# A change to a kernel

A Trainium2 kernel in raw Bass. Each change is traced through the code before it is run; then its result is given, and at the end why.

## The inputs

From the reference program:

~~~python
kernel_name = 'mk_gnn_resnorm_d1_gnn_r8_e929a3'
~~~

The reference program's inputs, by name, type and shape:

~~~text
x: float32 [12500, 64]
src: int32 [412500]
dst: int32 [412500]
edge_attr_18: float32 [412500, 18]
L0_gnn_qkv_w: float32 [64, 128]
L0_gnn_qkv_b: float32 [128]
L0_gnn_k_rpe_w: float32 [18, 32]
L0_gnn_k_rpe_b: float32 [32]
L0_gnn_q_rpe_w: float32 [18, 32]
L0_gnn_q_rpe_b: float32 [32]
L0_gnn_v_rpe_w: float32 [18, 64]
L0_gnn_v_rpe_b: float32 [64]
~~~

## The kernel

This version passes the check below. Parts that the changes do not touch are left out, as marked.

~~~python
import math
from contextlib import ExitStack
import numpy as np
import concourse.bass as bass
from concourse import mybir
F32 = mybir.dt.float32
BF16 = mybir.dt.bfloat16
I32 = mybir.dt.int32
ALU = mybir.AluOpType
ACT = mybir.ActivationFunctionType
AX = mybir.AxisListType
P = 128
N, E = 12500, 412500
DIM, H, D = 64, 4, 8
DH, VD = H * D, DIM // H
ATTR = 18
NB = math.ceil(N / P)
NN = NB * P
CT = 4
CE = CT * P
NS = 2
HALF = 2
NCH = math.ceil(E / (CE * NS * HALF)) * NS * HALF
EP = NCH * CE
NT = NCH * CT
SC = NCH // NS
TURNS = SC // HALF
TT = NS * HALF * CT
KV = DH + DIM
REC = KV + H
WP = 101
WG = NCH // WP
K_ROWS = CT * ATTR + 1
BIG = 1.0e30
S0 = 56
SP = 16
SUM = 8
RB = 4
GN = 14
SX = 16
RROWS = EP + S0 + SX
XG = 7
assert WP * WG == NCH and NCH % (NS * HALF) == 0 and NB % (2 * XG) == 0 and NT % (NS * 16) == 0 and NT // 32 % 2 == 1
def row_of(v):
    return v.rearrange("(a n) -> a n", a=1)
def gnn_kernel(nc, x, xT, src_lin, src_tiles, dst_lin, dst_tiles, attr, qkv_w, qkv_b, k_rpe_w, k_rpe_b,
               q_rpe_w, q_rpe_b, v_rpe_w, v_rpe_b, out):
    lo_dram = nc.dram_tensor("lo_dram", (NCH, CE), BF16, kind="Internal").ap()
    dl_dram = nc.dram_tensor("dl_dram", (NCH, CE), BF16, kind="Internal").ap()
    win_dram = nc.dram_tensor("win_dram", (NCH,), I32, kind="Internal").ap()
    over_dram = nc.dram_tensor("over_dram", (NCH,), F32, kind="Internal").ap()
    kv_dram = nc.dram_tensor("kv_dram", (NN, KV), F32, kind="Internal").ap()
    rec_dram = nc.dram_tensor("rec_dram", (RROWS, REC), F32, kind="Internal").ap()
    with ExitStack() as keep:
        def kept(name, shape, dt=F32):
            return keep.enter_context(nc.sbuf_tensor(name, shape, dt))
        T = dict(
# ... lines 58 to 70 left out
        T["lo_f"] = digits.enter_context(nc.sbuf_tensor("lo_f", [P, NT], F32))
        T["hi_f"] = digits.enter_context(nc.sbuf_tensor("hi_f", [P, NT], F32))
# ... lines 73 to 78 left out
def tables_stage(nc, T, xT, src_lin, src_tiles, dst_lin, qkv_w, qkv_b, k_rpe_w, k_rpe_b,
# ... lines 80 to 84 left out
    PER_TURN = 32
    GROUPS = ((0, 6), (6, 10), (16, 6), (22, 10))
    NG = len(GROUPS)
    COUNT_TURNS = NT // PER_TURN
    with ExitStack() as ctx:
        def sb(name, shape, dt=F32):
            return ctx.enter_context(nc.sbuf_tensor(name, shape, dt))
        def sem(name):
            return ctx.enter_context(nc.semaphore(name))
# ... lines 94 to 119 left out
        ps_hist = ctx.enter_context(nc.psum_tensor("ps_hist", [P, NS, 256], F32))
        ps_half = ctx.enter_context(nc.psum_tensor("ps_half", [P, 512], F32))
        ps_row = ctx.enter_context(nc.psum_tensor("ps_row", [P, 512], F32))
        ps_x = [ctx.enter_context(nc.psum_tensor(f"ps_x{i}", [P, 8, P], F32)) for i in range(2)]
# ... lines 124 to 142 left out
        def _(sp):
            sp.dma_start(src_i[:, :], src_tiles).then_inc(src_in, 16)
            sp.dma_start(srcl_i[:, :], src_lin.rearrange("(p t) -> p t", p=P)).then_inc(srcl_in, 16)
            sp.dma_start(dst_l[:, :, :], dst_lin.rearrange("(p g e) -> p g e", p=WP, g=WG)).then_inc(dst_in, 16)
            sp.dma_start(w_qkv[0:DIM, :], qkv_w).then_inc(w_in, 16)
            sp.dma_start(w_qkv[DIM:DIM + 1, :], row_of(qkv_b)).then_inc(w_in, 16)
            sp.wait_ge(w_zero, 1)
            for j in range(CT):
                for c, w, b in ((0, k_rpe_w, k_rpe_b), (DH, v_rpe_w, v_rpe_b), (KV, q_rpe_w, q_rpe_b)):
                    n = w.shape[1]
                    sp.dma_start(w_attr[ATTR * j:ATTR * (j + 1), j, c:c + n], w).then_inc(w_in, 16)
                    sp.dma_start(w_attr[K_ROWS - 1:K_ROWS, j, c:c + n], row_of(b)).then_inc(w_in, 16)
            sp.wait_ge(x_ones, 2)
            with sp.Fori(0, NB // (2 * XG)) as it:
                for i in range(2):
                    sp.wait_ge(x_done, 2 * it + i + 1)
                    sp.dma_start(xt[i][0:DIM, :], xT[:, bass.ds((2 * it + i) * XG * P, XG * P)]).then_inc(x_in[i], 16)
            sp.wait_ge(lo_made, 1)
            sp.dma_start(lo_dram.rearrange("c e -> (c e)").rearrange("(p t) -> p t", p=P), lo_lin[:, :]).then_inc(lo_out, 16)
            sp.wait_ge(loc_made, WG)
            sp.dma_start(dl_dram.rearrange("(p g) e -> p g e", p=WP), dst_loc[:, :, :]).then_inc(loc_out, 16)
            sp.wait_ge(win_made, 2)
            sp.dma_start(win_dram.rearrange("(p g) -> p g", p=WP), win_i[:, :]).then_inc(win_out, 16)
            sp.dma_start(over_dram.rearrange("(p g) -> p g", p=WP), over[:, :]).then_inc(win_out, 16)
            sp.wait_ge(win_out, 32)
            sp.dma_start(win_row[:, :], row_of(win_dram)).then_inc(win_in, 16)
            sp.dma_start(over_row[:, :], row_of(over_dram)).then_inc(win_in, 16)
            sp.wait_ge(kv_read, NB // XG)
            sp.dma_start(kv_dram.rearrange("(b p) f -> p b f", p=P), kvt[:, :, :]).then_inc(kv_out, 16)
            sp.wait_ge(kv_out, 16)
            sp.wait_ge(tail_zero, 1)
            sp.dma_start(rec_dram[EP:RROWS, :], tail[:, :]).then_inc(tail_out, 16)
            sp.wait_ge(tail_out, 16)
            sp.wait_ge(lo_out, 16)
            sp.wait_ge(loc_out, 16)
            sp.wait_ge(win_in, 32)
            sp.wait_ge(w_in, 16 * n_w)
        @block.gpsimd
        def _(pool):
            pool.iota(iota_i[:, :], pattern=[[1, P]], base=0, channel_multiplier=0).then_inc(iotas, 1)
            pool.iota(iota_pi[:, :], pattern=[[0, 1]], base=0, channel_multiplier=1).then_inc(iotas, 1)
            pool.memset(ident[:, :], 0.0).then_inc(diag, 1)
            pool.memset(later[:, :], 1.0).then_inc(diag, 1)
            pool.wait_ge(diag, 2)
            pool.affine_select(out=ident[:, :], in_=ident[:, :], compare_op=ALU.not_equal, fill=1.0,
                               base=0, pattern=[[-1, P]], channel_multiplier=1).then_inc(diag, 1)
            pool.affine_select(out=later[:, :], in_=later[:, :], compare_op=ALU.is_gt, fill=0.0,
                               base=0, pattern=[[1, P]], channel_multiplier=-1).then_inc(diag, 1)
            pool.wait_ge(diag, 4)
            pool.wait_ge(digits_made, 1)
            pool.wait_ge(half_made, 1)
            with pool.Fori(0, COUNT_TURNS) as it:
                for i in (1, 3):
                    first, n = GROUPS[i]
                    pool.wait_ge(hi_signs, NG * it + i + 1)
                    pool.tensor_tensor(above[i // 2][:, :, :],
                                       hi_f[:, bass.ds(PER_TURN * it + first, n)].unsqueeze(2).broadcast_to((P, n, NB + 1)),
                                       cols_half[:, :].unsqueeze(1).broadcast_to((P, n, NB + 1)),
                                       ALU.subtract).then_inc(subtracted, 1)
        @block.vector
        def _(dve):
            dve.memset(w_attr[:, :, :], 0.0).then_inc(w_zero, 1)
            dve.memset(xt[0][DIM:DIM + 1, :], 1.0).then_inc(x_ones, 1)
            dve.memset(xt[1][DIM:DIM + 1, :], 1.0).then_inc(x_ones, 1)
            dve.memset(tail[:, :], 0.0).then_inc(tail_zero, 1)
            dve.memset(ones[:, :], 1.0).then_inc(consts, 1)
# ... lines 209 to 214 left out
            def step(ins):
                nonlocal n
                n += 1
                ins.then_inc(steps, 1)
                dve.wait_ge(steps, n)
# ... lines 220 to 225 left out
            dve.wait_ge(consts, 5)
            dve.tensor_single_scalar(cols_half[:, :], iota_f[:, 0:NB + 1], -0.5, ALU.add).then_inc(half_made, 1)
            dve.wait_ge(srcl_in, 16)
            step(dve.tensor_single_scalar(dig_i[:, :], srcl_i[:, :], P - 1, ALU.bitwise_and))
# ... lines 230 to 236 left out
            for g in range(WG):
                dve.tensor_scalar(dst_loc[:, g, :], dst_l[:, g, :], win_f[:, g:g + 1], None,
                                  ALU.subtract).then_inc(loc_made, 1)
            with dve.Fori(0, COUNT_TURNS) as it:
                for i, (first, n_tiles) in enumerate(GROUPS):
# ... lines 242 to 268 left out
        def _(pe):
            pe.sem_inc(x_done, 2)
            pe.sem_inc(tallied, NG)
            pe.wait_ge(w_in, 16 * n_w)
            with pe.Fori(0, NB // (2 * XG)) as it:
                for i in range(2):
                    pe.wait_ge(x_in[i], 16 * it + 16)
                    pe.wait_ge(q_read, 2 * it + i + 1)
                    for b in range(XG):
                        last = nc.tensor.matmul(ps_x[i][:, b, :], xt[i][:, b * P:(b + 1) * P], w_qkv[:, :],
                                                start=True, stop=True)
                    last.then_inc(x_done, 1)
            pe.wait_ge(consts, 5)
            nc.tensor.matmul(ps_hist[:, :, 0:NB + 1], zeros[:, 0:P], zeros[:, :].rearrange("p (s b) -> p s b", s=NS),
                             start=True, stop=False, skip_group_check=True)
            def tally(it, streams):
                for i, (_, n_tiles) in enumerate(GROUPS):
                    pe.wait_ge(lo_rows, NG * it + i + 1)
                    pe.wait_ge(hi_signs, NG + NG * it + i + 1)
                    for k in range(n_tiles):
                        last = nc.tensor.matmul(ps_hist[:, streams[i], 0:NB + 1], h_lo[i][:, k, :], s_hi[i][:, k, :],
                                                start=False, stop=False, skip_group_check=True)
                    last.then_inc(tallied, 1)
            with pe.Fori(0, COUNT_TURNS // 2) as it:
                tally(it, (0, 0, 0, 0))
            tally(COUNT_TURNS // 2, (0, 0, 1, 1))
            with pe.Fori(COUNT_TURNS // 2 + 1, COUNT_TURNS) as it:
                tally(it, (1, 1, 1, 1))
            pe.wait_ge(sums_made, 1)
            pe.wait_ge(diag, 4)
            nc.tensor.matmul(ps_row[:, 0:1], later[:, :], incl[:, NB - 1:NB], start=True,
                             stop=True).then_inc(rows_summed, 1)
        @block.scalar
        def _(act):
            act.sem_inc(q_read, 2)
            act.sem_inc(hi_signs, NG)
            with act.Fori(0, NB // (2 * XG)) as it:
                for i in range(2):
                    act.wait_ge(x_done, 2 + 2 * it + i + 1)
                    act.activation(kvt[:, bass.ds((2 * it + i) * XG, XG), :], ps_x[i][:, 0:XG, DH:DH + KV], ACT.Copy).then_inc(kv_read, 1)
                    act.activation(q_tab[:, bass.ds((2 * it + i) * XG, XG), :], ps_x[i][:, 0:XG, 0:DH], ACT.Copy,
                                   scale=float(D) ** -0.5).then_inc(q_read, 1)
            act.wait_ge(half_made, 1)
            act.wait_ge(digits_made, 1)
            act.activation(ps_half[:, 0:NB + 1], cols_half[:, :], ACT.Copy).then_inc(half_copied, 1)
            act.wait_ge(half_copied, 1)
            with act.Fori(0, COUNT_TURNS) as it:
                for i, (first, n_tiles) in enumerate(GROUPS):
                    act.wait_ge(tallied, NG * it + i + 1)
                    if i % 2:
                        act.wait_ge(subtracted, 2 * it + i // 2 + 1)
                        last = act.activation(s_hi[i][:, :, :], above[i // 2][:, :, :], ACT.Sign)
                    else:
                        for k in range(n_tiles):
                            last = act.activation(s_hi[i][:, k, :], ps_half[:, 0:NB + 1], ACT.Sign, scale=-1.0,
                                                  bias=hi_f[:, bass.ds(PER_TURN * it + first + k, 1)])
                    last.then_inc(hi_signs, 1)
def sort_stage(nc, T, attr, dst_tiles, lo_dram, dl_dram, kv_dram, rec_dram):
    iota_row, iota_f, iota_p, ident, later = (T[k] for k in ("iota_row", "iota_f", "iota_p", "ident", "later"))
    lo_f, hi_f, base, w_attr, win_row, flag = (T[k] for k in ("lo_f", "hi_f", "base", "w_attr", "win_row", "flag"))
    UNITS = [(u, s) for u in range(HALF) for s in range(NS)]
    with ExitStack() as ctx:
        def sb(name, shape, dt=F32):
            return ctx.enter_context(nc.sbuf_tensor(name, shape, dt))
        def sem(name):
            return ctx.enter_context(nc.semaphore(name))
        NU = len(UNITS)
# ... lines 336 to 355 left out
        def pb(name, shape):
            return ctx.enter_context(nc.psum_tensor(name, shape, F32))
# ... lines 358 to 378 left out
        LOADS = {False: 16 * 4, True: 16 * 2}
        def unit_chunk(it, u, s):
            return s * SC + it * HALF + u
        def turns(eng, turn):
            with eng.Fori(0, TURNS - 1) as it:
                turn(it, False)
            turn(TURNS - 1, True)
        def load_loop(sp, general):
            with sp.Fori(0, TURNS) as it:
                for c, (u, s) in enumerate(UNITS):
                    chunk = unit_chunk(it, u, s)
                    sp.wait_ge(feats, NU * it + c + 1)
                    sp.dma_start(at[c][0:K_ROWS - 1, :],
                                 attr[bass.ds(chunk, 1), :, :].rearrange("a k e -> (a k) e")).then_inc(loaded[c], 16)
                    sp.dma_start(lo_b[c][:, :], spread(lo_dram, chunk)).then_inc(loaded[c], 16)
                    if not general:
                        sp.dma_start(dst_b[c][:, :], spread(dl_dram, chunk)).then_inc(loaded[c], 16)
                        w = sp.value_load(win_row[0:1, bass.ds(chunk, 1)], min_val=0, max_val=NN - P)
                        sp.dma_start(kvw[c][:, :], kv_dram[bass.ds(w, P), :]).then_inc(loaded[c], 16)
        def send_loop(pool, general):
            def turn(it, first):
                for u in range(HALF):
                    for c in range(NS * u, NS * u + NS):
                        if general:
                            pool.wait_ge(dst_x_made, NU * it + c + 1)
                            pool.sem_inc(chunks_sent, 1)
                            for j in range(CT):
                                pool.indirect_dma_start(kvg[c][:, j, :], None, kv_dram,
                                                        bass.IndirectOffsetOnAxis(dst_x[c][:, j:j + 1], 0)).then_inc(kv_got[c], 16)
                    for c in range(NS * u, NS * u + NS):
                        pool.wait_ge(recs_made, NS + NU * it + c + 1)
# ... lines 410 to 412 left out
                        for j in range(CT):
                            pool.indirect_dma_start(rec_dram[:, :], bass.IndirectOffsetOnAxis(place_i[c][:, j:j + 1], 0),
                                                    recs[c][:, j, :], None).then_inc(scattered[c], 16)
                        if c:
                            pool.wait_ge(scattered[c - 1], 16 * CT * it + 16 * CT)
                            pool.sem_inc(units_free, 1)
                        elif not first:
                            pool.wait_ge(scattered[NU - 1], 16 * CT * it)
                            pool.sem_inc(units_free, 1)
            pool.sem_inc(units_free, NU)
            turn(0, True)
            with pool.Fori(1, TURNS) as it:
                turn(it, False)
            pool.wait_ge(scattered[NU - 1], 16 * CT * TURNS)
        def vector_loop(dve, general):
            def columns(it, u, s):
                c = NS * u + s
                half = HALF * it + u
                dve.wait_ge(loaded[c], LOADS[general] * it + LOADS[general])
                if not (isinstance(half, int) and half == 0):
                    dve.wait_ge(counted[s], 1 + CT * (half - 1))
                dve.tensor_scalar(lo_hotT[c][:, :], lo_b[c][:, :], iota_p[:, 0:1], None, ALU.is_equal).then_inc(lo_hotT_made, 1)
                dve.wait_ge(feats, NU * it + c + 1)
                if general:
                    dve.tensor_copy(dst_x[c][:, :], dst_i[:, bass.ds(unit_chunk(it, u, s) * CT, CT)]).then_inc(dst_x_made, 1)
                else:
                    dve.tensor_scalar(dst_hotT[c][:, :], dst_b[c][:, :], iota_p[:, 0:1], None,
                                      ALU.is_equal).then_inc(dst_hotT_made, 1)
            def rows(it, u, s):
                c = NS * u + s
                t = unit_chunk(it, u, s) * CT
                dve.tensor_tensor(lo_hot[c][:, :, :], iota_row[:, :].unsqueeze(1).broadcast_to((P, CT, P)),
                                  lo_f[:, bass.ds(t, CT)].unsqueeze(2).broadcast_to((P, CT, P)), ALU.is_equal)
                dve.tensor_tensor(hi_hot[c][:, :, :], iota_row[:, 0:NB].unsqueeze(1).broadcast_to((P, CT, NB)),
                                  hi_f[:, bass.ds(t, CT)].unsqueeze(2).broadcast_to((P, CT, NB)),
                                  ALU.is_equal).then_inc(hots_made, 1)
            def turn(it, last):
                for u in range(HALF):
                    half = HALF * it + u
                    def pick(m):
                        dve.wait_ge(looked, CT * half + m + 1)
                        for s in range(NS):
                            c = NS * u + s
                            dve.tensor_tensor_reduce(
                                out=picked[m % 2][s][:, :], in0=hi_hot[c][:, m, :],
                                in1=ps_look[m % 2][:, P * s:P * s + NB], scale=1.0, scalar=0.0, op0=ALU.mult,
                                op1=ALU.add, accum_out=place[c][:, m:m + 1]).then_inc(placed, 1)
                    nit, nu = (it, u + 1) if u + 1 < HALF else (it + 1, 0)
                    if not (last and nu == 0):
                        columns(nit, nu, 0)
                        pick(0)
                        columns(nit, nu, 1)
                        pick(1)
                        rows(nit, nu, 0)
                        pick(2)
                        rows(nit, nu, 1)
                    else:
                        for m in range(CT - 1):
                            pick(m)
                    for s in range(NS):
                        c = NS * u + s
                        dve.wait_ge(kv_copied, NU * it + c + 1)
                        dve.tensor_tensor(qk[s][:, :, :], ps_feat[s][:, :, KV:KV + DH], recs[c][:, :, 0:DH],
                                          ALU.mult).then_inc(dotted, 1)
                    pick(3)
                    for s in range(NS):
                        c = NS * u + s
                        dve.wait_ge(dotted, NU * it + c + 1)
                        dve.tensor_reduce(recs[c][:, :, KV:REC], qk[s][:, :, :].rearrange("p j (h d) -> p j h d", h=H),
                                          AX.X, ALU.add).then_inc(recs_made, 1)
                    for s in range(NS):
                        c = NS * u + s
# ... lines 485 to 487 left out
            for s in range(NS):
                columns(0, 0, s)
                rows(0, 0, s)
            turns(dve, turn)
        def tensor_loop(pe, general):
            def match(it, u, m):
                half = HALF * it + u
                for s in range(NS):
                    pe.wait_ge(lo_hotT_made, NS * half + s + 1)
                if m or not isinstance(half, int) or half:
                    pe.wait_ge(masked, CT * half + m)
                nc.tensor.matmul(ps_eq[m % 2][:, 0:NS * P], ident_b[:, :], not_later[:, :, :], start=True, stop=False)
                for s in range(NS):
                    eT = lo_hotT[NS * u + s][:, P * m:P * (m + 1)]
                    last = nc.tensor.matmul(ps_eq[m % 2][:, P * s:P * (s + 1)], eT, eT, start=False, stop=(s == NS - 1))
                last.then_inc(matched, 1)
            def turn(it, last_turn):
                for u in range(HALF):
                    half = HALF * it + u
                    def attributes(s):
                        c = NS * u + s
                        pe.wait_ge(loaded[c], LOADS[general] * it + LOADS[general])
                        pe.wait_ge(recs_made, NS * half + s + 1)
                        nc.tensor.matmul(ps_feat[s][:, :, :], at[c][:, :], w_attr[:, :, :], start=True, stop=False)
                    def at_dst(s):
                        c = NS * u + s
                        if general:
                            pe.wait_ge(kv_got[c], 16 * CT * it + 16 * CT)
                        else:
                            pe.wait_ge(dst_hotT_made, NU * it + c + 1)
                        for j in range(CT):
                            hotT = ident[:, :] if general else dst_hotT[c][:, P * j:P * (j + 1)]
                            kv = kvg[c][:, j, :] if general else kvw[c][:, :]
                            last = nc.tensor.matmul(ps_feat[s][:, j, 0:KV], hotT, kv, start=False, stop=(j == CT - 1))
                        last.then_inc(feats, 1)
# ... lines 523 to 538 left out
                    for m in range(CT):
                        if m + 1 < CT:
                            match(it, u, m + 1)
                        elif not (last_turn and nu == 0):
                            match(nit, nu, 0)
                        look(m)
# ... lines 545 to 547 left out
            match(0, 0, 0)
            turns(pe, turn)
        def scalar_loop(act, general):
            def earlier(half, m):
                act.wait_ge(matched, CT * half + m + 1)
                act.activation(same[m % 2][:, :, :], ps_eq[m % 2][:, 0:NS * P].rearrange("p (s e) -> p s e", s=NS),
                               ACT.Relu).then_inc(masked, 1)
            def turn(it, last):
                for u in range(HALF):
                    half = HALF * it + u
                    for m in range(CT):
                        if m + 1 < CT:
                            earlier(half, m + 1)
                        elif not (last and u == HALF - 1):
                            earlier(half + 1, 0)
                        for s in range(NS):
                            act.wait_ge(counted[s], 1 + CT * half + m + 1)
                            act.activation(free_rec[s][:, :], ps_cnt[s][:, 0:NB], ACT.Copy).then_inc(next_ready[s], 1)
                        if 1 <= m <= NS:
                            s = m - 1
                            c = NS * u + s
                            act.wait_ge(feats, NU + NU * it + c + 1)
                            act.wait_ge(units_free, NU * it + c + 1)
                            act.activation(recs[c][:, :, 0:KV], ps_feat[s][:, :, 0:KV], ACT.Copy).then_inc(kv_copied, 1)
            earlier(0, 0)
            turns(act, turn)
        def both_ways(eng, loop):
            general = eng.value_load(flag[0:1, 0:1], min_val=0, max_val=1)
            with eng.If(general < 1):
                loop(eng, False)
            with eng.Else():
                loop(eng, True)
        block = ctx.enter_context(nc.Block())
        @block.sync
        def _(sp):
            sp.dma_start(dst_i[:, :], dst_tiles).then_inc(dst_in, 16)
            sp.wait_ge(ones_set, NU)
            both_ways(sp, load_loop)
        @block.gpsimd
        def _(pool):
            both_ways(pool, send_loop)
        @block.vector
        def _(dve):
            for s in range(NS):
                dve.tensor_single_scalar(not_later[:, s, :], later[:, :], -1.0, ALU.add).then_inc(consts, 1)
            dve.tensor_copy(ident_b[:, :], ident[:, :]).then_inc(consts, 1)
            for c in range(NU):
                dve.memset(at[c][:, :], 1.0).then_inc(ones_set, 1)
            dve.sem_inc(placed, 2 * NS)
            dve.sem_inc(recs_made, NS)
            dve.wait_ge(dst_in, 16)
            both_ways(dve, vector_loop)
        @block.tensor
        def _(pe):
            for s in range(NS):
                pe.sem_inc(counted[s], 1)
            pe.sem_inc(feats, NU)
            pe.wait_ge(consts, NS + 1)
            for s in range(NS):
                nc.tensor.matmul(ps_cnt[s][:, 0:NB], ident[:, :], base[:, s, :], start=True, stop=False,
                                 skip_group_check=True)
            both_ways(pe, tensor_loop)
        @block.scalar
        def _(act):
            act.sem_inc(masked, 1)
            for s in range(NS):
                act.activation(free_rec[s][:, :], base[:, s, :], ACT.Copy).then_inc(next_ready[s], 1)
            both_ways(act, scalar_loop)
def spread(table, chunk):
    return table[bass.ds(chunk, 1), :].partition_broadcast(P).rearrange("p a e -> p (a e)")
def attend_stage(nc, T, x, rec_dram, out):
    iota_f, ident, q_tab, base, deg = (T[k] for k in ("iota_f", "ident", "q_tab", "base", "deg"))
    with ExitStack() as ctx:
        def sb(name, shape, dt=F32):
            return ctx.enter_context(nc.sbuf_tensor(name, shape, dt))
        def sem(name):
            return ctx.enter_context(nc.semaphore(name))
        more_dram = nc.dram_tensor("more_dram", (NB,), I32, kind="Internal").ap()
        start_i = sb("start_i", [P, NB], I32)
        most = sb("most", [NB, 1])
        more_i = sb("more_i", [NB, 1], I32)
        more = sb("more", [1, NB], I32)
        next_x = sb("next_x", [P, NB])
        left = sb("left", [P, NB])
        y = sb("y", [P, NB, DIM])
        sq = sb("sq", [P, GN, DIM])
        idx = [sb(f"idx{i}", [P, 1], I32) for i in range(RB)]
        rec = [sb(f"rec{i}", [P, S0, REC]) for i in range(RB)]
        neg = [sb(f"neg{i}", [P, H]) for i in range(RB)]
        den = [sb(f"den{i}", [P, H]) for i in range(RB)]
        qk = [sb(f"qk_s{i}", [P, S0, DH]) for i in range(2)]
        lg = [sb(f"lg{i}", [P, H, S0]) for i in range(2)]
        prob = [sb(f"prob{i}", [P, H, S0]) for i in range(2)]
        msg = [sb(f"msg{i}", [P, S0, DIM]) for i in range(2)]
        past = [sb(f"past{i}", [P, S0]) for i in range(2)]
        acc = [sb(f"acc{i}", [P, DIM]) for i in range(2)]
        idx_x = sb("idx_x", [P, 1], I32)
        rec_x = sb("rec_x", [P, SX, REC])
        qk_x = sb("qk_x", [P, SX, DH])
        lg_x = sb("lg_x", [P, H, SX])
        past_x = sb("past_x", [P, SX])
        prob_x = sb("prob_x", [P, H, SX])
        msg_x = sb("msg_x", [P, SX, DIM])
        neg_x, fall, fall_e, den_x = (sb(k, [P, H]) for k in ("neg_x", "fall", "fall_e", "den_x"))
        acc_x = sb("acc_x", [P, DIM])
        mean = sb("mean", [P, NB])
        rstd = sb("rstd", [P, NB])
        eps = sb("eps", [P, 1])
        ps_deg = ctx.enter_context(nc.psum_tensor("ps_deg", [NB, 512], F32))
        ps_sum = [ctx.enter_context(nc.psum_tensor(f"ps_sum{i}", [P, SUM, DIM], F32)) for i in range(2)]
        x_in, deg_up, more_made, more_out, more_in = (sem(n) for n in ("xs_in", "deg_up", "more_made", "more_out", "more_in"))
        ends, eps_set, rooted, normed, y_out = sem("ends"), sem("eps_set"), sem("rooted"), sem("normed"), sem("y_out")
        rec_in = [sem(f"rec_in{i}") for i in range(RB)]
        idx_made, qk_made, dotted_all, with_edge, with_past, topped, maxed, expd, dve_spent, pool_spent, summed = (
            sem(n) for n in ("idx_made", "qk_made", "dotted_all", "with_edge", "with_past", "topped", "maxed", "expd",
                             "dve_spent", "pool_spent", "summed"))
        past_made, whole, den_safe, den_inv, scaled, added = (
            sem(n) for n in ("past_made", "whole", "den_safe", "den_inv", "scaled", "added"))
        xi_made, xr_in, x_maxed, x_expd, x_steps = (sem(n) for n in ("xi_made", "xr_in", "x_maxed", "x_expd", "x_steps"))
        gathers = sem("gathers")
        MORE = 16
        BEFORE_NORM = 6
        def steps(eng, step):
            for b in range(2):
                step(b, b, 0)
            with eng.Fori(0, (NB - 2 - RB) // RB) as it:
                for j in range(RB):
                    step(RB * it + 2 + j, 2 + j, it)
            for b in range(NB - RB, NB):
                step(b, b, 0)
        def is_last(b, n):
            return isinstance(b, int) and b >= NB - n
        def is_first(b, n):
            return isinstance(b, int) and b < n
        def by_head(t):
            return t.rearrange("p (h d) -> p h d", h=H)
        def further(eng, b, passes, one):
            m = eng.value_load(more[0:1, bass.ds(b, 1)], min_val=0, max_val=EP)
            with eng.If(m > 0):
                with eng.Fori(0, m):
                    one(eng.snap(passes))
                    eng.reg_add(passes, passes, 1)
        def count(eng, name):
            passes = eng.alloc_register(name)
            eng.reg_mov(passes, 0)
            return passes
        block = ctx.enter_context(nc.Block())
        @block.sync
        def _(sp):
            sp.dma_start(y[:, :, :], x.rearrange("(b p) f -> p b f", p=P)).then_inc(x_in, 16)
            sp.wait_ge(more_made, 1)
            sp.dma_start(more_dram.rearrange("(b a) -> b a", a=1), more_i[:, :]).then_inc(more_out, 16)
            sp.wait_ge(more_out, 16)
            sp.dma_start(more[:, :], row_of(more_dram)).then_inc(more_in, 16)
            full = N // P
            for g in range(NB // GN):
                sp.wait_ge(normed, g + 1)
                b0, b1 = g * GN, min((g + 1) * GN, full)
                sp.dma_start(out[b0 * P:b1 * P, :].rearrange("(b p) f -> p b f", p=P), y[:, b0:b1, :]).then_inc(y_out, 16)
            sp.dma_start(out[full * P:N, :], y[0:N - full * P, full, :]).then_inc(y_out, 16)
            sp.wait_ge(y_out, 16 * (NB // GN + 1))
        @block.gpsimd
        def _(pool):
            def gather(r, b):
                pool.indirect_dma_start(rec[r][:, :, :].rearrange("p s f -> p (s f)"), None, rec_dram[:, :],
                                        bass.IndirectOffsetOnAxis(idx[r][:, 0:1], 0)).then_inc(rec_in[r], 16)
            def products(r, b, turn):
                pool.wait_ge(rec_in[r], 16 * turn + 16)
                pool.tensor_tensor(qk[r % 2][:, :, :], rec[r][:, :, 0:DH],
                                   q_tab[:, bass.ds(b, 1), :].broadcast_to((P, S0, DH)), ALU.mult).then_inc(qk_made, 1)
            def step(b, j, turn):
                r = j % RB
                pool.wait_ge(expd, b + 1)
                if not is_first(b, 2):
                    pool.wait_ge(summed, b - 1)
                products_of_values(pool, rec[r], prob[r % 2], msg[r % 2], S0 - SP, S0).then_inc(pool_spent, 1)
                if not is_last(b, 2):
                    pool.wait_ge(maxed, b + 1)
                    products((j + 2) % RB, b + 2, turn + (j + 2) // RB)
                if not is_first(b, 2):
                    further(pool, b - 2, passes, gather_more)
                if not is_last(b, RB):
                    pool.wait_ge(idx_made, b + RB + 1)
                    pool.wait_ge(dve_spent, b + 1)
                    pool.wait_ge(pool_spent, b + 1)
                    pool.sem_inc(gathers, 1)
                    gather(r, b + RB)
            def gather_more(done):
                pool.wait_ge(xi_made, done + 1)
                pool.sem_inc(gathers, 1)
                pool.indirect_dma_start(rec_x[:, :, :].rearrange("p s f -> p (s f)"), None, rec_dram[:, :],
                                        bass.IndirectOffsetOnAxis(idx_x[:, 0:1], 0)).then_inc(xr_in, 16)
            for b in range(RB):
                pool.wait_ge(idx_made, b + 1)
                gather(b, b)
            products(0, 0, 0)
            products(1, 1, 0)
            pool.wait_ge(more_in, 16)
            passes = count(pool, "pool_passes")
            steps(pool, step)
            for b in range(NB - 2, NB):
                further(pool, b, passes, gather_more)
        @block.tensor
        def _(pe):
            nc.tensor.transpose(ps_deg[:, 0:P], deg[:, :], ident[:, :]).then_inc(deg_up, 1)
            def step(b, j, turn):
                i = j % 2
                pe.wait_ge(dve_spent, b + 1)
                pe.wait_ge(pool_spent, b + 1)
                for k in range(0, S0, SUM):
                    last = nc.tensor.matmul(ps_sum[i][:, :, :], ident[:, :], msg[i][:, k:k + SUM, :], start=(k == 0),
                                            stop=(k + SUM == S0))
                last.then_inc(summed, 1)
            steps(pe, step)
        @block.vector
        def _(dve):
            n = 0
            def end(ins):
                nonlocal n
                n += 1
                ins.then_inc(ends, 1)
                dve.wait_ge(ends, n)
            dve.memset(eps[:, :], 1e-5).then_inc(eps_set, 1)
            end(dve.tensor_copy(start_i[:, :], base[:, 0, :]))
            for b in range(RB):
                dve.tensor_copy(idx[b][:, :], start_i[:, b:b + 1]).then_inc(idx_made, 1)
            dve.wait_ge(deg_up, 1)
            end(dve.reduce_max(most[:, :], ps_deg[:, 0:P], AX.X))
            end(dve.tensor_scalar(most[:, :], most[:, :], float(SX - 1 - S0), 0.0, ALU.add, ALU.max))
            end(dve.tensor_copy(more_i[:, :], most[:, :]))
            dve.tensor_single_scalar(more_i[:, :], more_i[:, :], int(math.log2(SX)), ALU.arith_shift_right).then_inc(more_made, 1)
            end(dve.tensor_single_scalar(left[:, :], deg[:, :], -float(S0), ALU.add))
            end(dve.tensor_scalar(next_x[:, :], base[:, 0, :], float(S0), float(EP), ALU.add, ALU.min))
            dve.wait_ge(x_in, 16)
            def logit_ops(b, j):
                r, i = j % RB, j % 2
                by_slot = lg[i][:, :, :].rearrange("p h s -> p s h")
                def dot():
                    dve.tensor_scalar(past[i][:, :], iota_f[:, 0:S0], deg[:, bass.ds(b, 1)], -BIG, ALU.is_ge,
                                      ALU.mult).then_inc(past_made, 1)
                    dve.wait_ge(qk_made, b + 1)
                    dve.tensor_reduce(by_slot, qk[i][:, :, :].rearrange("p s (h d) -> p s h d", h=H), AX.X,
                                      ALU.add).then_inc(dotted_all, 1)
                def edge():
                    dve.wait_ge(dotted_all, b + 1)
                    dve.tensor_tensor(by_slot, by_slot, rec[r][:, :, KV:REC], ALU.add).then_inc(with_edge, 1)
                def beyond():
                    dve.wait_ge(with_edge, b + 1)
                    dve.wait_ge(past_made, b + 1)
                    dve.tensor_tensor(lg[i][:, :, :], lg[i][:, :, :], past[i][:, :].unsqueeze(1).broadcast_to((P, H, S0)),
                                      ALU.add).then_inc(with_past, 1)
                def top():
                    dve.wait_ge(with_past, b + 1)
                    dve.tensor_reduce(neg[r][:, :], lg[i][:, :, :], AX.X, ALU.max, negate=True).then_inc(topped, 1)
                def bound():
                    dve.wait_ge(topped, b + 1)
                    dve.tensor_single_scalar(neg[r][:, :], neg[r][:, :], BIG / 2, ALU.min).then_inc(maxed, 1)
                return dot, edge, beyond, top, bound
            def sum_ops(b, j):
                r, i = j % RB, j % 2
                row = y[:, bass.ds(b, 1), :].rearrange("p a f -> p (a f)")
                def gather_sums():
                    dve.wait_ge(summed, b + 1)
                    dve.tensor_reduce(acc[i][:, :], ps_sum[i][:, :, :].rearrange("p s f -> p f s"), AX.X,
                                      ALU.add).then_inc(whole, 1)
                def more_and_safe():
                    further(dve, b, passes, lambda done: one_more(b, r, i, done))
                    dve.tensor_single_scalar(den[r][:, :], den[r][:, :], 1e-16, ALU.add).then_inc(den_safe, 1)
                def invert():
                    dve.wait_ge(den_safe, b + 1)
                    dve.reciprocal(den[r][:, :], den[r][:, :]).then_inc(den_inv, 1)
                def scale():
                    dve.wait_ge(den_inv, b + 1)
                    dve.wait_ge(whole, b + 1)
                    dve.tensor_tensor(by_head(acc[i][:, :]), by_head(acc[i][:, :]),
                                      den[r][:, :].unsqueeze(2).broadcast_to((P, H, VD)), ALU.mult).then_inc(scaled, 1)
                def add():
                    dve.wait_ge(scaled, b + 1)
                    dve.tensor_tensor(row, acc[i][:, :], row, ALU.add).then_inc(added, 1)
                return gather_sums, more_and_safe, invert, scale, add
            def one_more(b, r, i, done):
                kx = 0
                def chain(ins):
                    nonlocal kx
                    kx += 1
                    ins.then_inc(x_steps, 1)
                    dve.wait_ge(x_steps, MORE * done + kx)
                at_b = bass.ds(b, 1)
                by_slot = lg_x[:, :, :].rearrange("p h s -> p s h")
                dve.wait_ge(whole, b + 1)
                dve.tensor_copy(idx_x[:, :], next_x[:, at_b]).then_inc(xi_made, 1)
                chain(dve.tensor_scalar(past_x[:, :], iota_f[:, 0:SX], left[:, at_b], -BIG, ALU.is_ge, ALU.mult))
                chain(dve.tensor_scalar(next_x[:, at_b], next_x[:, at_b], float(SX), float(EP), ALU.add, ALU.min))
                chain(dve.tensor_single_scalar(left[:, at_b], left[:, at_b], -float(SX), ALU.add))
                dve.wait_ge(xr_in, 16 * done + 16)
                chain(dve.tensor_tensor(qk_x[:, :, :], rec_x[:, :, 0:DH], q_tab[:, at_b, :].broadcast_to((P, SX, DH)), ALU.mult))
                chain(dve.tensor_reduce(by_slot, qk_x[:, :, :].rearrange("p s (h d) -> p s h d", h=H), AX.X, ALU.add))
                chain(dve.tensor_tensor(by_slot, by_slot, rec_x[:, :, KV:REC], ALU.add))
                chain(dve.tensor_tensor(lg_x[:, :, :], lg_x[:, :, :], past_x[:, :].unsqueeze(1).broadcast_to((P, H, SX)), ALU.add))
                chain(dve.tensor_reduce(neg_x[:, :], lg_x[:, :, :], AX.X, ALU.max, negate=True))
                chain(dve.tensor_tensor(neg_x[:, :], neg_x[:, :], neg[r][:, :], ALU.min))
                dve.tensor_tensor(fall[:, :], neg_x[:, :], neg[r][:, :], ALU.subtract).then_inc(x_maxed, 1)
                dve.wait_ge(x_maxed, done + 1)
                chain(dve.tensor_copy(neg[r][:, :], neg_x[:, :]))
                dve.wait_ge(x_expd, done + 1)
                chain(dve.tensor_tensor(den[r][:, :], den[r][:, :], fall_e[:, :], ALU.mult))
                chain(dve.tensor_tensor(den[r][:, :], den[r][:, :], den_x[:, :], ALU.add))
                chain(dve.tensor_tensor(by_head(acc[i][:, :]), by_head(acc[i][:, :]),
                                        fall_e[:, :].unsqueeze(2).broadcast_to((P, H, VD)), ALU.mult))
                chain(products_of_values(dve, rec_x, prob_x, msg_x, 0, SX))
                chain(dve.tensor_reduce(acc_x[:, :], msg_x[:, :, :].rearrange("p s f -> p f s"), AX.X, ALU.add))
                chain(dve.tensor_tensor(acc[i][:, :], acc[i][:, :], acc_x[:, :], ALU.add))
                assert kx == MORE, kx
            def step(b, j, turn):
                r, i = j % RB, j % 2
                nothing = (lambda: None,) * 5
                dot, edge, beyond, top, bound = nothing if is_last(b, 1) else logit_ops(b + 1, j + 1)
                gather_sums, more_and_safe, invert, scale, add = nothing if is_first(b, 2) else sum_ops(b - 2, j - 2)
                half = (S0 - SP) // 2
                gather_sums()
                dot()
                more_and_safe()
                dve.wait_ge(expd, b + 1)
                products_of_values(dve, rec[r], prob[i], msg[i], 0, half)
                edge()
                invert()
                products_of_values(dve, rec[r], prob[i], msg[i], half, S0 - SP).then_inc(dve_spent, 1)
                beyond()
                scale()
                if not is_last(b, RB):
                    dve.tensor_copy(idx[r][:, :], start_i[:, bass.ds(b + RB, 1)]).then_inc(idx_made, 1)
                top()
                add()
                bound()
            dve.wait_ge(more_in, 16)
            passes = count(dve, "dve_passes")
            for op in logit_ops(0, 0):
                op()
            steps(dve, step)
            for b in range(NB - 2, NB):
                for op in sum_ops(b, b):
                    op()
            dve.wait_ge(added, NB)
            for g in range(NB // GN):
                rows = y[:, g * GN:(g + 1) * GN, :]
                m, v = mean[:, g * GN:(g + 1) * GN], rstd[:, g * GN:(g + 1) * GN]
                end(dve.tensor_reduce(m, rows, AX.X, ALU.add))
                end(dve.tensor_single_scalar(m, m, 1.0 / DIM, ALU.mult))
                end(dve.tensor_tensor(rows, rows, m.unsqueeze(2).broadcast_to((P, GN, DIM)), ALU.subtract))
                end(dve.tensor_tensor(sq[:, :, :], rows, rows, ALU.mult))
                end(dve.tensor_reduce(v, sq[:, :, :], AX.X, ALU.add))
            dve.wait_ge(rooted, 1)
            end(dve.reciprocal(rstd[:, :], rstd[:, :]))
            for g in range(NB // GN):
                rows = y[:, g * GN:(g + 1) * GN, :]
                dve.tensor_tensor(rows, rows, rstd[:, g * GN:(g + 1) * GN].unsqueeze(2).broadcast_to((P, GN, DIM)),
                                  ALU.mult).then_inc(normed, 1)
            assert n == BEFORE_NORM + 5 * (NB // GN) + 1, n
        @block.scalar
        def _(act):
            def exps(p, logits, negated, total, done):
                for h in range(H):
                    last = act.activation(p[:, h, :], logits[:, h, :], ACT.Exp, bias=negated[:, h:h + 1],
                                          accum_out=total[:, h:h + 1])
                last.then_inc(done, 1)
            def softmax(b, j):
                act.wait_ge(maxed, b + 1)
                exps(prob[j % 2], lg[j % 2], neg[j % RB], den[j % RB], expd)
            def one_more(done):
                act.wait_ge(x_maxed, done + 1)
                act.activation(fall_e[:, :], fall[:, :], ACT.Exp)
                exps(prob_x, lg_x, neg_x, den_x, x_expd)
            def step(b, j, turn):
                if not is_first(b, 2):
                    further(act, b - 2, passes, one_more)
                if not is_last(b, 1):
                    softmax(b + 1, j + 1)
            act.wait_ge(more_in, 16)
            passes = count(act, "act_passes")
            softmax(0, 0)
            steps(act, step)
            for b in range(NB - 2, NB):
                further(act, b, passes, one_more)
            act.wait_ge(eps_set, 1)
            act.wait_ge(ends, BEFORE_NORM + 5 * (NB // GN))
            act.activation(rstd[:, :], rstd[:, :], ACT.Sqrt, bias=eps[:, 0:1], scale=1.0 / DIM).then_inc(rooted, 1)
def products_of_values(eng, rec, prob, msg, s0, s1):
    return eng.tensor_tensor(
        msg[:, s0:s1, :].rearrange("p s (h d) -> p s h d", h=H),
        rec[:, s0:s1, DH:KV].rearrange("p s (h d) -> p s h d", h=H),
        prob[:, :, s0:s1].rearrange("p h s -> p s h").unsqueeze(3).broadcast_to((P, s1 - s0, H, VD)), ALU.mult)
def kernel(x, src, dst, edge_attr_18, L0_gnn_qkv_w, L0_gnn_qkv_b, L0_gnn_k_rpe_w, L0_gnn_k_rpe_b,
           L0_gnn_q_rpe_w, L0_gnn_q_rpe_b, L0_gnn_v_rpe_w, L0_gnn_v_rpe_b):
    import concourse.bacc as bacc
    from concourse.bass_utils import run_bass_kernel_spmd
    x, src, dst, attr = (np.asarray(a) for a in (x, src, dst, edge_attr_18))
    pad = (N + np.arange(EP - E) % (NN - N)).astype(np.int32)
    src = np.concatenate([src, pad])
    dst = np.concatenate([dst, pad])
    attr = np.concatenate([attr, np.zeros((EP - E, ATTR), attr.dtype)])
    x = np.concatenate([x, np.zeros((NN - N, DIM), x.dtype)])
    arrays = {
        "x": x,
        "xT": np.ascontiguousarray(x.T),
        "src_lin": src,
        "src_tiles": np.ascontiguousarray(src.reshape(NT, P).T),
        "dst_lin": dst,
        "dst_tiles": np.ascontiguousarray(dst.reshape(NT, P).T),
        "attr": np.ascontiguousarray(attr.reshape(NCH, CT, P, ATTR).transpose(0, 1, 3, 2)).reshape(NCH, CT * ATTR, P),
        "qkv_w": L0_gnn_qkv_w, "qkv_b": L0_gnn_qkv_b, "k_rpe_w": L0_gnn_k_rpe_w, "k_rpe_b": L0_gnn_k_rpe_b,
        "q_rpe_w": L0_gnn_q_rpe_w, "q_rpe_b": L0_gnn_q_rpe_b, "v_rpe_w": L0_gnn_v_rpe_w, "v_rpe_b": L0_gnn_v_rpe_b,
    }
    nc = bacc.Bacc("TRN2", target_bir_lowering=False, num_devices=1)
    feed, args = {}, []
    for name, a in arrays.items():
        a = np.ascontiguousarray(a)
        feed[f"in_{name}"] = a
        args.append(nc.dram_tensor(f"in_{name}", a.shape, mybir.dt.from_np(a.dtype), kind="ExternalInput").ap())
    args.append(nc.dram_tensor("out_y", (N, DIM), F32, kind="ExternalOutput").ap())
    gnn_kernel(nc, *args)
    r = run_bass_kernel_spmd(nc, [feed], core_ids=[0])
    return r.results[0]["out_y"]
~~~

## The check

Each version is built for the chip and then run in the instruction-level simulator with its race detector on. The run must end, and the outputs must be finite and agree with the reference within bounds. A version can fail by a data race, a semaphore race, a deadlock, NaN or inf, wrong values, a read of memory that it has not written, or a refusal by the build. The simulator fills memory that was never written with NaN and refuses most reads of bytes that still belong to an earlier tile.

## Change 1, to the kernel above

~~~diff
--- before.py
+++ after.py
@@ -717,13 +717,13 @@
                                    q_tab[:, bass.ds(b, 1), :].broadcast_to((P, S0, DH)), ALU.mult).then_inc(qk_made, 1)
             def step(b, j, turn):
                 r = j % RB
+                if not is_last(b, 2):
+                    pool.wait_ge(dotted_all, b + 1)
+                    products((j + 2) % RB, b + 2, turn + (j + 2) // RB)
                 pool.wait_ge(expd, b + 1)
                 if not is_first(b, 2):
                     pool.wait_ge(summed, b - 1)
                 products_of_values(pool, rec[r], prob[r % 2], msg[r % 2], S0 - SP, S0).then_inc(pool_spent, 1)
-                if not is_last(b, 2):
-                    pool.wait_ge(maxed, b + 1)
-                    products((j + 2) % RB, b + 2, turn + (j + 2) // RB)
                 if not is_first(b, 2):
                     further(pool, b - 2, passes, gather_more)
                 if not is_last(b, RB):
~~~

### Trace

1. The diff has two hunks, both in the gpsimd `step` of `attend_stage`.
   - Added at the top of the step: `pool.wait_ge(dotted_all, b + 1)` and `products((j + 2) % RB, b + 2, ...)`. It touches `qk[b % 2]`, `rec[(b + 2) % RB]`, `q_tab`, `rec_in` and `qk_made`.
   - Removed after the `products_of_values` call: the same `products` call and its `pool.wait_ge(maxed, b + 1)`. The product for b+2 now precedes the pool's waits on `expd` and `summed`, and also its value product for b.

2. Is the overwrite of `qk[b % 2]` safe under the weaker wait? Its last reader is `dve.tensor_reduce(by_slot, qk[i]...).then_inc(dotted_all, 1)`. dot(b) is increment b+1. At b=0 the wait is 1, met by dot(0), and qk[0] is free. At b=1 the wait is 2, met by dot(1) in the vector step 0. At b=50 it is 51. Only the vector engine increments `dotted_all`, one dot at a time, so the read of qk is ordered before the write.

3. Is `rec[(b + 2) % RB]` filled in time? `products` waits `rec_in[r] >= 16 * turn + 16`. In the loop j runs 2..5, so `(j + 2) // RB` is 1 and the turn is it+1, matching block 4·it+4 and later. gather(b+2) is issued in pool step b-2, or in the prologue for blocks 0 to 3. For b=95 the product is for 97; steps 96 and 97 skip it. The indices hold.

4. Can the new wait deadlock? dot(b) runs in vector step b-1 and needs `qk_made >= b + 1`, supplied by pool step b-2 or the prologue. Ahead of it, `gather_sums` needs `summed >= b - 2`, which pool steps up to b-3 have fed. The old `expd` wait already implied dot(b), so no cycle appears.

5. What did the old place of the product order besides qk? The pool formerly ran values(b) and then products(b+2), so `qk_made >= b + 3` came after values(b). values(b) reads `prob[r % 2]`, that is `prob[b % 2]`, slots 40 to 55. ACT's `softmax(b + 2)` rewrites the whole of that buffer through `exps(prob[j % 2], ...)`. Its only wait is `act.wait_ge(maxed, b + 1)` with its own block number, so `maxed >= b + 3` here.

6. With b=0: softmax(2) is in ACT step 1 and waits `maxed >= 3`. That is bound(2) in vector step 1, behind dot(2), which waits `qk_made >= 3`. The third increment is products(2) in pool step 0, now ahead of values(0). So this chain no longer includes values(0), which reads `prob[0]` and increments `pool_spent` to 1.

7. Does another path carry values(b) to softmax(b+2)? Vector step b+1 runs `gather_sums` for b-1, waiting `summed >= b`; the tensor step b-1 waits `pool_spent >= b`, covering values(b-1) only. At b=0 there is no such call at all. `expd >= b + 2` comes from softmax(b+1), whose chain reaches products(b+1) in pool step b-1, also before values(b). The vector's own product of block b precedes its later ops, but covers only slots 0 to 39.

8. Could `further` close it? ACT's extra pass in step 1 is skipped by `is_first(b, 2)`. Later, it is taken only when `more` is above zero and would pass through a pool gather after values; with zero passes nothing is added. At b=0 the gap stands regardless. At b=50, softmax(52) against values(50) has the same gap when block 49 has no extra pass.

9. Other buffers: the `msg` rewrite waits on `summed`; the `rec` refill waits on `dve_spent` and `pool_spent`; `lg[b % 2]` is rewritten by dot(b+2) after vector step b has waited `expd >= b + 1`. These remain ordered.

10. Weighing: the fault is an unordered read of `prob[b % 2]` by the pool against a write by ACT, starting with block 0 and block 2. In practice the pool's read, 16 slots long, probably finishes long before vector step 1 reaches bound(2), so values might well come out right. The ordering is missing on every schedule, though, and a race detector would be expected to report it first. The forecast is a data race.

Verdict before the run: it fails with a data race (chance of passing: 8 in 100).

### Result

The version failed with a data race.

~~~text
RaceCondition: Single-core race (core 0)
WRITE(prob0) without proper synchronization with prior op READ(prob0) which is Pool instruction #3453, but this WRITE is only synchronized with Pool instructions through #3452.
Prior Instruction I-3305 :  PL TensorTensor wait:S[expd]>=1 out=[dt.float32@msg0_set+2560:[[3584, 128], [1, 1024]]] in=[dt.float32@rec0_set+4032:[[5600, 128], [100, 16], [1, 64]], dt.float32@prob0_set+40:[[224, 128], [1, 16], [56, 4], [0, 16]]] op=AluOpType.mult  update:S[pool_spent]++1
Current Instruction I-5360 : ACT Activation wait:S[maxed]>=3 out=[dt.float32@prob0_set:[[224, 128], [1, 56]], dt.float32@den2_set:[[4, 128], [1, 1]]] in=[dt.float32@lg0_set:[[224, 128], [1, 56]], dt.float32@neg2_set:[[4, 128], [1, 1]], 1, 0] func=ActivationFunctionType.Exp 
~~~

## Trying a fix

Steps 5 to 7 found it: I-3305, Pool #3453, is values(0) reading `prob0`; I-5360 is softmax(2), whose `maxed` wait of 3 covers Pool only through #3452. The ACT write itself needs the `pool_spent` count of block b-2, leaving the product early.

~~~diff
--- before.py
+++ after.py
@@ -913,4 +913,6 @@
             def softmax(b, j):
                 act.wait_ge(maxed, b + 1)
+                if not is_first(b, 2):
+                    act.wait_ge(pool_spent, b - 1)
                 exps(prob[j % 2], lg[j % 2], neg[j % RB], den[j % RB], expd)
             def one_more(done):
~~~

softmax(b) rewrites the buffer of block b-2, whose pool read raises `pool_spent` to b-1, so the new wait orders every reuse; blocks 0 and 1 reuse nothing. The pool's values(b-2) needs only softmax(b-2) and earlier sums, so no cycle appears, even with extra passes. Counts in the loop follow `b`. The remaining risk is a second unordered pair that this report hid, but the other buffers of the moved product appear ordered. Chance of passing: 91 in 100.

The patched version passed the check.

The run confirms that the added `pool_spent` wait closes the race with the product still early; that version was not run on a chip. The patch cures the fault with one needed order and gives up only the softmax overtaking that pool read. The forecast's "needs only softmax(b-2) and earlier sums" is too narrow: values(b-2) is also queued behind products(b), with its `dotted_all` and `rec_in` waits. The code shows no other place to mend.

## Why change 1 failed

An engine may overwrite a buffer that another engine reads only behind a wait whose chain contains the last such read. Before the change, the pool queue placed each value product ahead of the `qk_made` increment that ACT's `maxed` wait depends on, and for the reported pair that order alone protected `prob`.

By the code of the failing version, no semaphore holds ACT back from a late Pool read. The Trainium skill's overview calls unsynchronized access to the same memory by independent engines a real hazard, so a chip is exposed too (not run).

The trace in hindsight. The forecast before the first run was right. Steps 5 and 6 decided it, and they hold.

Step 7's count "`summed >= b`" for vector step b+1 agrees with `gather_sums` of block b-1. Its "At b=0 there is no such call at all" also agrees with `is_first(b, 2)`.

The failing run settles the doubt of steps 7 and 8 for block 0: no other path orders the read. The gap at b=50 was not reported, since the run stopped at block 2. Step 1 miscounts: the printed diff is one hunk with an added and a removed block, not two hunks, and nothing rests on that count. The patched version passed without relying on extra passes: its wait follows the block number.

To carry over. When an instruction is moved ahead of another on the same queue, list every semaphore the moved one increments and check whether a consumer relied on that increment to cover the instruction it has now overtaken, here the read of `prob` that ACT later overwrites.
